# A change to a kernel

A Trainium2 kernel in raw Bass. Each change is traced through the code before it is run; then its result is given, and at the end why.

## The inputs

From the reference program:

~~~python
kernel_name = 'mk_gnn_preln_d2_gnn_r8_32da44'
~~~

The reference program's inputs, by name, type and shape:

~~~text
x: float32 [6250, 64]
src: int32 [200000]
dst: int32 [200000]
edge_attr_64: float32 [200000, 64]
L0_gnn_W: float32 [64, 64]
L0_gnn_b: float32 [64]
L1_gnn_msg_W1: float32 [192, 64]
L1_gnn_msg_b1: float32 [64]
L1_gnn_msg_W2: float32 [64, 64]
L1_gnn_msg_b2: float32 [64]
L1_gnn_upd_W1: float32 [128, 64]
L1_gnn_upd_b1: float32 [64]
L1_gnn_upd_W2: float32 [64, 64]
L1_gnn_upd_b2: float32 [64]
~~~

## The kernel

This version passes the check below. Parts that the changes do not touch are left out, as marked.

~~~python
import concourse.bass as bass
from concourse import mybir
from concourse.alu_op_type import AluOpType as ALU
# ... lines 4 to 10 stand in the diff
    E = src.shape[0]
    P = 128
    NB = 50
    NP = NB * P
    NFULL, NREST = N // P, N % P
    T = 8
    SB = T * P
    NSB = -(-E // SB)
    U = 4
    NIT = NSB // U
    assert NSB % U == 0 and NP >= N + 64
    CH = -(-E // (P * P))
    COLS = CH * P
    W = 64
# ... lines 25 to 30 stand in the diff
    b_dram = nc.dram_tensor("b_rows", (NP, D), f32, kind="Internal").ap()
    cnt_dram = nc.dram_tensor("count_by_node", (NB, P), f32, kind="Internal").ap()
    def wide(ap, axis, n):
        shape = list(ap.shape)
        shape[axis] = n
        return ap.broadcast_to(shape)
    ctx = ExitStack()
    with ctx:
        def sb(name, shape, dt=f32):
            return ctx.enter_context(nc.sbuf_tensor(name, shape, dt))
        def sem(name):
            return ctx.enter_context(nc.semaphore(name))
# ... lines 43 to 49 stand in the diff
        b_l0 = sb("b_l0", [P, D])
        w_ab = sb("w_ab", [P, 2 * D])
        b_msg1 = sb("b_msg1", [P, D])
# ... lines 53 to 56 left out
        raw = sb("raw", [P, CH, P], i32)
        rawf = sb("rawf", [P, CH, P])
        srci = sb("srci", [P, COLS], i32)
        dstf = sb("dstf", [P, COLS])
        rel = sb("rel", [P, NSB, T])
        tmp_e = sb("tmp_e", [P, NSB, T])
        base_fast = sb("base_fast", [P, NSB])
        base = sb("base", [P, NSB])
        base_i = sb("base_i", [1, NSB], i32)
        base_pass = sb("base_pass", [P, NSB])
        bad = sb("bad", [P, 1])
        general = sb("general", [P, 1])
        fast = sb("fast", [P, 1])
        passes_i = sb("passes_i", [1, 1], i32)
        X = sb("X", [P, NB, D])
        H = sb("H", [P, NB + 1, D])
        Y = sb("Y", [P, NB, D])
        Z = sb("Z", [P, NB, D])
        hT = sb("hT", [P, NB * P])
# ... lines 76 to 78 left out
        acc = sb("acc", [D + 1, NP])
        s1 = sb("s1", [P, NB])
# ... lines 81 to 84 left out
        cnt = sb("cnt", [P, NB])
        cntT = sb("cntT", [NB, P])
# ... lines 87 to 101 stand in the diff
        s_x = sem("s_x")
        s_wt = sem("s_wt")
        s_tab = sem("s_tab")
        s_v = sem("s_v")
        s_rawf = sem("s_rawf")
        s_tabT = sem("s_tabT")
        s_srci = sem("s_srci")
# ... lines 109 to 112 left out
        s_bad = sem("s_bad")
        s_badp = sem("s_badp")
        s_mode = sem("s_mode")
# ... lines 116 to 121 left out
        s_tr = sem("s_tr")
        s_trc = sem("s_trc")
        s_mm = sem("s_mm")
        s_mmc = sem("s_mmc")
        s_cntT = sem("s_cntT")
        s_cntTc = sem("s_cntTc")
        s_cntd = sem("s_cntd")
        s_cntr = sem("s_cntr")
        s_gd = sem("s_gd")
        s_abd = sem("s_abd")
        s_stT = sem("s_stT")
        s_stc = sem("s_stc")
        s_gelu_in = sem("s_gelu_in")
        s_gelu = sem("s_gelu")
        s_deg = sem("s_deg")
        s_dsq = sem("s_dsq")
# ... lines 138 to 145 stand in the diff
        s_u2c = sem("s_u2c")
        s_u3 = sem("s_u3")
        s_u3c = sem("s_u3c")
        s_aclr = sem("s_aclr")
# ... lines 150 to 164 stand in the diff
        added = sem("added")
        relu_done = sem("relu_done")
        E_ROWS = E // P - (CH - 1) * P
        E_REST = E - (E // P) * P
        src_v, dst_v = (t[0:(CH - 1) * P * P].rearrange("(c q e) -> q c e", q=P, e=P) for t in (src, dst))
# ... lines 170 to 172 left out
        def for_superblocks(eng, step):
            with eng.Fori(0, NIT - 1) as i:
                for k in range(U):
# ... lines 176 to 181 stand in the diff
            sp.wait_ge(s_pad, 1)
            for n, (view, t) in enumerate(((dst_v, dst), (src_v, src))):
                if n:
                    sp.wait_ge(s_rawf, 1)
                sp.dma_start(raw[:, 0:CH - 1, :], view).then_inc(s_raw[n], 16)
                sp.dma_start(raw[0:E_ROWS, CH - 1, :],
                             t[(CH - 1) * P * P:TAIL].rearrange("(q e) -> q e", e=P)).then_inc(s_raw[n], 16)
# ... lines 189 to 205 left out
            sp.dma_start(src_dram, srci[:, :]).then_inc(s_srcd, 16)
            sp.wait_ge(s_srcd, 16)
            sp.wait_ge(s_cntTc, 1)
            sp.dma_start(cnt_dram, cntT[:, :]).then_inc(s_cntd, 16)
            sp.wait_ge(s_cntd, 16)
            sp.wait_ge(s_acc0, 1)
            sp.dma_start(acc[D:D + 1, :], cnt_dram.rearrange("(a b) p -> a (b p)", a=1)).then_inc(s_cntr, 16)
            sp.wait_ge(s_mmc, NB // T + 1)
# ... lines 214 to 224 stand in the diff
            sp.wait_ge(s_abd, 32)
            def load_superblock(r, s, k, tiles, rest):
                sp.wait_ge(summed[1], r * NSB + s + 1)
                if rest is None:
                    for half in range(2):
                        sp.dma_start(eo[:, k, half * 4:half * 4 + 4, 0:D],
                                     edge_x[bass.ds(s * SB + half * 4 * P, 4 * P), :].rearrange("(t p) d -> p t d", p=P)
# ... lines 232 to 236 left out
                b0 = sp.value_load(base_i[0:1, bass.ds(s, 1)], min_val=0, max_val=NP - W)
# ... lines 238 to 254 left out
            sp.dma_start(out[0:NFULL * P, :].rearrange("(b p) d -> p b d", p=P), Y[:, 0:NFULL, :]).then_inc(s_out, 16)
            sp.dma_start(out[NFULL * P:N, :], Y[0:NREST, NFULL, :]).then_inc(s_out, 16)
            sp.wait_ge(s_out, 32)
            sp.wait_ge(s_cntr, 16)
            sp.wait_ge(s_gd, 16)
# ... lines 260 to 266 stand in the diff
            nc.gpsimd.memset(zeros[:, :], 0.0).then_inc(s_const, 1)
            pool.wait_ge(s_const, 1)
            nc.gpsimd.affine_select(out=ident[:, :], in_=ones[:, :], compare_op=ALU.is_equal, fill=0.0, base=0,
                                    pattern=[[-1, P]], channel_multiplier=1).then_inc(s_const, 1)
            nc.gpsimd.affine_select(out=first_row[:, :], in_=ones[:, :], compare_op=ALU.is_equal, fill=0.0, base=0,
# ... lines 272 to 299 stand in the diff
            def link(ins):
                chain[0] += 1
                ins.then_inc(s_v, 1)
                dve.wait_ge(s_v, chain[0])
            V = nc.vector
# ... lines 305 to 313 stand in the diff
            for c in range(0, CH, 4):
                m = min(4, CH - c)
                dve.wait_ge(s_tabT, c // 4 + 1)
                link(V.tensor_copy(dsti[:, c * P:(c + m) * P], psum[:, c // 4, 0:m * P]))
                link(V.tensor_copy(dstf[:, c * P:(c + m) * P], psum[:, c // 4, 0:m * P]))
            V.memset(s1[:, :], 0.0).then_inc(s_dst_ready, 1)
            link(V.tensor_scalar(dsti[:, :], dsti[:, :], 127, None, ALU.bitwise_and))
            link(V.tensor_copy(dlo, dsti[:, 0:NSB * T]))
# ... lines 322 to 327 stand in the diff
                    cols = bass.ds((2 * i + k) * T, T)
                    V.tensor_tensor(one_lo[:, k, :, :], digit[:, :, :],
                                    wide(dlo_b[:, cols].rearrange("p (c t) -> p c t", c=1), 1, P), ALU.is_equal)
# ... lines 331 to 358 stand in the diff
            dve.wait_ge(s_dsq, 1)
# ... lines 360 to 366 stand in the diff
                link(V.tensor_reduce(s1[:, :], X[:, :, :], AX, ALU.add))
                link(V.tensor_scalar(mean[:, :], s1[:, :], 1.0 / D, None, ALU.mult))
                link(V.tensor_tensor(Y[:, :, :], X[:, :, :], bc(mean), ALU.subtract))
                link(V.tensor_tensor(Z[:, :, :], Y[:, :, :], Y[:, :, :], ALU.mult))
                V.tensor_reduce(s2[:, :], Z[:, :, :], AX, ALU.add).then_inc(s_var[n], 1)
                dve.wait_ge(s_std[n], 1)
                link(V.reciprocal(rstd[:, :], std[:, :]))
                V.scalar_tensor_tensor(H[:, 1:NB + 1, :], Y[:, :, :], 0.0, bc(rstd), ALU.max, ALU.mult).then_inc(s_hready[n], 1)
            def edge_pass_setup(r, layer):
# ... lines 376 to 380 left out
                V.tensor_tensor(rel[:, :, :], dst3, base3, ALU.subtract).then_inc(s_pass[layer], 1)
                dve.wait_ge(s_pass[layer], r + 1)
                dve.sem_inc(s_turn[2], 1)
            s_setup = [None]
            def link_r(ins):
                n, r, s, per = s_setup[0]
                s_setup[0] = (n + 1, r, s, per)
# ... lines 388 to 396 stand in the diff
                m = min(4, NB - c)
                dve.wait_ge(s_tr, c // 4 + 1)
                V.tensor_copy(hT[0:D, c * P:(c + m) * P], psum[0:D, (c // 4) % 2, 0:m * P]).then_inc(s_trc, 1)
            for c in range(0, NB, T):
                m = min(T, NB - c)
                dve.wait_ge(s_mm, c // T + 1)
# ... lines 403 to 420 stand in the diff
                        V.tensor_tensor(msg[:, k % 2, :, :], psum[:, 4 + k % 2, :].rearrange("p (t d) -> p t d", d=D),
                                        rows[:, k, :, :], ALU.add).then_inc(added, 1)
                    def add_sums(i, k, b0):
                        n = r * NSB + i * U + k
                        dve.wait_ge(acc_add[layer], n + 2)
                        dve.wait_ge(summed[layer], n + U + 1)
                        V.tensor_tensor(acc[0:D, bass.ds(b0, W)], acc[0:D, bass.ds(b0, W)], psum[0:D, 6 + k % 2, 0:W],
                                        ALU.add).then_inc(acc_add[layer], 1)
                    def step(i, k, last):
                        b0 = dve.value_load(base_i[0:1, bass.ds(i * U + k, 1)], min_val=0, max_val=NP - W)
                        if not last or k + 3 < U:
                            onehots_of(*ahead(i, k, 3))
                        if layer == 1:
                            add_rows(i, k)
                        add_sums(i, k, b0)
                    if layer == 1:
                        dve.wait_ge(counts_reset[1], r + 1)
                        dve.sem_inc(s_turn[2], 1)
                    for k in range(3):
# ... lines 440 to 474 stand in the diff
                q = c // 512
                dve.wait_ge(s_u1, q + 1)
                V.tensor_copy(hT[0:D, c:c + m], psum[0:D, q % 2, 0:m]).then_inc(s_u1c, 1)
            dve.wait_ge(s_u1, NP // 512 + 1)
            V.memset(acc[D:D + 1, :], 1.0).then_inc(s_one_row, 1)
            for c in range(0, NB, T):
                m = min(T, NB - c)
                dve.wait_ge(s_u3, c // T + 1)
                V.tensor_tensor(Y[:, c:c + m, :], psum[:, 4 + (c // T) % 2, 0:m * D].rearrange("p (b d) -> p b d", d=D),
# ... lines 484 to 496 stand in the diff
            passes = act.value_load(passes_i[0:1, 0:1], min_val=1, max_val=PASSES)
            with act.Fori(0, passes) as r:
                def copy_transposed(i, k, older):
                    n = r * NSB + i * U + k
# ... lines 501 to 509 left out
                def step(i, k, last):
                    if not last or k + 2 < U:
                        copy_transposed(*ahead(i, k, 2), True)
                    relu(i, k)
# ... lines 514 to 516 left out
            act.wait_ge(s_wt, 11 * 16)
            for c in range(0, NP, 512):
                m = min(512, NP - c)
                q = c // 512
                act.wait_ge(s_u2, q + 1)
                nc.scalar.activation(acc[0:D, c:c + m], psum[0:D, 2 + q % 2, 0:m], ACT.Relu, bias=b_upd1[:, :]).then_inc(s_u2c, 1)
# ... lines 523 to 529 stand in the diff
                    ins = TT.transpose(psum[:, c // 4, (c % 4) * P:(c % 4 + 1) * P], rawf[:, c, :], ident[:, :])
                    if c % 4 == 3 or c == CH - 1:
# ... lines 532 to 538 stand in the diff
                for k in range(2):
                    pe.wait_ge(s_oh, 2 * i + k + 1)
                    for t in range(T):
# ... lines 542 to 552 stand in the diff
                c = b // 4
                if b % 4 == 0 and c >= 2:
                    pe.wait_ge(s_trc, c - 1)
                ins = TT.transpose(psum[0:D, c % 2, (b % 4) * P:(b % 4 + 1) * P], H[:, b + 1, :], ident[:, :])
                if b % 4 == 3 or b == NB - 1:
                    ins.then_inc(s_tr, 1)
            pe.wait_ge(s_wt, 11 * 16)
            pe.wait_ge(s_trc, (NB + 3) // 4)
            for b in range(NB):
                c = b // T
                if b % T == 0 and c >= 2:
                    pe.wait_ge(s_mmc, c - 1)
                ins = TT.matmul(psum[:, 2 + c % 2, (b % T) * D:(b % T + 1) * D], hT[0:D, b * P:(b + 1) * P], w_l0[:, :],
                                start=True, stop=True)
                if b % T == T - 1 or b == NB - 1:
                    ins.then_inc(s_mm, 1)
# ... lines 569 to 592 stand in the diff
                if b % T == 0 and c >= 2:
                    pe.wait_ge(s_stc, c)
                ins = TT.transpose(psum[:, c % 2, (b % T) * D:(b % T + 1) * D], acc[0:D, b * P:(b + 1) * P], ident[0:D, 0:D])
                if b % T == T - 1 or b == NB - 1:
                    ins.then_inc(s_stT, 1)
            pe.wait_ge(s_hready[1], 1)
            for b in range(NB):
# ... lines 600 to 602 left out
                ins = TT.transpose(psum[:, c % 2, (b % 4) * P:(b % 4 + 1) * P],
# ... lines 604 to 643 left out
                def step(i, k, last):
                    if not last or k + 2 < U:
                        transpose_edges(*ahead(i, k, 2))
                    if not last or k + 1 < U:
                        edge_and_target_terms(*ahead(i, k, 1))
                    sum_messages(i, k)
# ... lines 650 to 695 left out
~~~

## The check

Each version is built for the chip and then run in the instruction-level simulator with its race detector on. The run must end, and the outputs must be finite and agree with the reference within bounds. A version can fail by a data race, a semaphore race, a deadlock, NaN or inf, wrong values, a read of memory that it has not written, or a refusal by the build. The simulator fills memory that was never written with NaN and refuses most reads of bytes that still belong to an earlier tile.

## Change 1, to the kernel above

~~~diff
--- before.py
+++ after.py
@@ -4,7 +4,7 @@
 from contextlib import ExitStack
 def gnn_two_layers(nc: bass.Bass, x, src, dst, edge_x, l0_w, l0_b, msg_w1, msg_b1, msg_w2, msg_b2,
                    upd_w1, upd_b1, upd_w2, upd_b2, out):
-    f32, i32, bf16 = mybir.dt.float32, mybir.dt.int32, mybir.dt.bfloat16
+    f32, i32, bf16, fp16 = mybir.dt.float32, mybir.dt.int32, mybir.dt.bfloat16, mybir.dt.float16
     ACT = mybir.ActivationFunctionType
     AX = mybir.AxisListType.X
     N, D = x.shape
@@ -25,6 +25,18 @@
     PASSES = -(-N // W)
     HI = 50
     LN_EPS = 1e-5
+    SLOTS = 8
+    HS = -(-N // P)
+    KEYS = HS * SLOTS
+    BT = P // SLOTS
+    NPART = 3
+    BW = 2 * W
+    MB, MS = 10, 8
+    NMIX = 7
+    NCB = NMIX * MB
+    S0 = NCB * BT // T
+    assert S0 + NMIX * MS == NSB and MS % U == 0 and MB % 2 == 0
+    ADDS = MB + MS
     src_dram = nc.dram_tensor("src_by_tile", (P, COLS), i32, kind="Internal").ap()
     g_dram = nc.dram_tensor("g_rows", (NP, D), f32, kind="Internal").ap()
     a_dram = nc.dram_tensor("a_rows", (NP, D), f32, kind="Internal").ap()
@@ -43,7 +55,8 @@
         ident = sb("ident", [P, P])
         first_row = sb("first_row", [P, P])
         ones = sb("ones", [P, P])
-        iota_w = sb("iota_w", [P, W])
+        iota_bw = sb("iota_bw", [P, BW])
+        iota_w = iota_bw[:, 0:W]
         digit = sb("digit", [P, P, T], bf16)
         eps_t = sb("eps_t", [P, 1])
         w_l0 = sb("w_l0", [D, D])
@@ -87,15 +100,31 @@
         dis = sb("dis", [P, NB])
         idx = sb("idx", [P, U, T], i32)
         rows = sb("rows", [P, U, T, D])
-        eo = sb("eo", [P, U, T, 2 * D])
+        work = sb("work", [P, (HS + 1) * NPART * D // 2])
+        gtab = work[:, :].bitcast(bf16).rearrange("p (h k d) -> p h k d", k=NPART, d=D)
+        eo = work[:, 0:U * T * 2 * D].rearrange("p (u t d) -> p u t d", u=U, t=T)
         wb = sb("wb", [P, U, D])
         eoT = sb("eoT", [P, 2, T, P])
+        onehot0 = eoT[:, :, :, :].rearrange("p a t e -> p (a t e)").rearrange("p (u t c) -> p u t c", u=U, t=T)
         msg = sb("msg", [P, 2, T, D])
+        counts = hT[:, 0:HS * P].bitcast(bf16).rearrange("p (a h m) -> p a h m", a=2, h=HS)
+        keys = Z[:, :, :].rearrange("p b d -> p (b d)")[:, 0:BT * KEYS // 2].bitcast(fp16).rearrange("p (t k) -> p t k", t=BT)
+        key_digit = sb("key_digit", [P, KEYS], fp16)
+        key_of = raw[:, :, :].rearrange("p c e -> p (c e)")[:, 0:NSB * T].bitcast(f32)
+        raw_flat = rawf[:, :, :].rearrange("p c e -> p (c e)")
+        src_lo_i = raw_flat[:, 0:NSB * T].bitcast(i32)
+        src_lo = raw_flat[:, 0:NSB * T // 2].bitcast(bf16)
+        expand = rows[:, :, :, :].rearrange("p u t d -> p (u t d)")[:, 0:T * P].rearrange("p (q m) -> p q m", m=P)
+        slot_i = sb("slot_i", [P, 1], i32)
+        slot = sb("slot", [P, 1])
+        slot_node = sb("slot_node", [P, CH * T])
+        slot_tmp = sb("slot_tmp", [P, NCB])
+        part = sb("part", [P, 2, D])
+        slot_oh = sb("slot_oh", [P, 2, BW])
         one_lo = sb("one_lo", [P, 2, P, T], bf16)
         one_hi = sb("one_hi", [P, 2, HI, T], bf16)
         zeros = sb("zeros", [P, P], bf16)
         psum = ctx.enter_context(nc.psum_tensor("psum", [P, 8, 512], f32))
-        wT = hT
         s_const = sem("s_const")
         s_pad = sem("s_pad")
         s_raw = [sem("s_raw_dst"), sem("s_raw_src")]
@@ -138,8 +167,8 @@
         s_dis = sem("s_dis")
         s_acc0 = sem("s_acc0")
         s_wc = sem("s_wc")
-        s_pass = [sem("s_pass0"), sem("s_pass1")]
-        s_pdone = [sem("s_pdone0"), sem("s_pdone1")]
+        s_pass = [sem(f"s_pass{l}") for l in range(3)]
+        s_pdone = [sem(f"s_pdone{l}") for l in range(3)]
         s_u1 = sem("s_u1")
         s_u1c = sem("s_u1c")
         s_u2 = sem("s_u2")
@@ -150,15 +179,23 @@
         s_one_row = sem("s_one_row")
         s_turn = [sem("s_turn_pool"), sem("s_turn_sp"), sem("s_turn_dve"), sem("s_turn_pe")]
         s_out = sem("s_out")
-        idx_in = [[sem(f"idx_in{l}_{k}") for k in range(U)] for l in range(2)]
-        gathered = [[sem(f"gathered{l}_{k}") for k in range(U)] for l in range(2)]
-        rows_free = [sem("rows_free0")]
-        onehot = [sem(f"onehot{l}") for l in range(2)]
-        summed = [sem(f"summed{l}") for l in range(2)]
-        acc_add = [sem(f"acc_add{l}") for l in range(2)]
+        idx_in = [[sem(f"idx_in{l}_{k}") for k in range(U)] for l in range(3)]
+        gathered = [[sem(f"gathered{l}_{k}") for k in range(U)] for l in range(3)]
+        onehot = [sem(f"onehot{l}") for l in range(3)]
+        summed = [sem(f"summed{l}") for l in range(3)]
+        acc_add = [sem(f"acc_add{l}") for l in range(3)]
+        key_ready = sem("key_ready")
+        counted = sem("counted")
+        evacuated = sem("evacuated")
+        multiplied = sem("multiplied")
+        part_ready = sem("part_ready")
+        placed = sem("placed")
+        s_gtab = sem("s_gtab")
+        s_tile0 = sem("s_tile0")
+        s_slots = sem("s_slots")
         e_in = [sem(f"e_in{k}") for k in range(U)]
         b_in = [sem(f"b_in{k}") for k in range(U)]
-        counts_reset = [sem(f"counts_reset{l}") for l in range(2)]
+        counts_reset = [sem(f"counts_reset{l}") for l in range(3)]
         transposed = sem("transposed")
         eoT_ready = sem("eoT_ready")
         pre_done = sem("pre_done")
@@ -176,6 +213,16 @@
                     step(i, k, False)
             for k in range(U):
                 step(NIT - 1, k, True)
+        def mixed_bodies(eng, step):
+            for j in range(MB):
+                step(0, j)
+            with eng.Fori(1, NMIX) as i:
+                for j in range(MB):
+                    step(i, j)
+        def place_gathered(k):
+            return 1 + 2 * k
+        def place_counted(j):
+            return 2 * j if j <= MS else MS + j
         block = ctx.enter_context(nc.Block())
         @block.sync
         def _(sp):
@@ -214,11 +261,16 @@
             sp.dma_start(g_dram.rearrange("(b p) d -> p b d", p=P), Y[:, :, :]).then_inc(s_gd, 16)
             sp.wait_ge(s_mode, 1)
             passes = sp.value_load(passes_i[0:1, 0:1], min_val=1, max_val=PASSES)
-            with sp.Fori(0, passes) as r:
-                with sp.Fori(0, NIT) as i:
-                    for k in range(U):
-                        sp.wait_ge(rows_free[0], r * NSB + i * U + k + 1)
-                        sp.dma_start(idx[:, k, :], src_dram[:, bass.ds((i * U + k) * T, T)]).then_inc(idx_in[0][k], 16)
+            with sp.Fori(0, NMIX) as i:
+                for k in range(MS):
+                    sp.wait_ge(summed[0], i * MS + k + 1)
+                    sp.dma_start(idx[:, k % U, :], src_dram[:, bass.ds((i * MS + k + S0) * T, T)]).then_inc(idx_in[0][k % U], 16)
+            with sp.If(passes > 1):
+                with sp.Fori(0, passes) as r:
+                    with sp.Fori(0, NIT) as i:
+                        for k in range(U):
+                            sp.wait_ge(summed[2], r * NSB + i * U + k + 1)
+                            sp.dma_start(idx[:, k, :], src_dram[:, bass.ds((i * U + k) * T, T)]).then_inc(idx_in[2][k], 16)
             sp.wait_ge(s_mmc, 2 * (NB // T + 1))
             sp.dma_start(a_dram.rearrange("(b p) d -> p b d", p=P), Y[:, :, :]).then_inc(s_abd, 16)
             sp.dma_start(b_dram.rearrange("(b p) d -> p b d", p=P), Z[:, :, :]).then_inc(s_abd, 16)
@@ -260,7 +312,7 @@
         @block.gpsimd
         def _(pool):
             nc.gpsimd.memset(ones[:, :], 1.0).then_inc(s_const, 1)
-            nc.gpsimd.iota(iota_w[:, :], [[1, W]], base=0, channel_multiplier=0,
+            nc.gpsimd.iota(iota_bw[:, :], [[1, BW]], base=0, channel_multiplier=0,
                            allow_small_or_imprecise_dtypes=True).then_inc(s_const, 1)
             nc.gpsimd.iota(digit[:, :, :], [[1, P], [0, T]], base=0, channel_multiplier=0,
                            allow_small_or_imprecise_dtypes=True).then_inc(s_const, 1)
@@ -272,28 +324,42 @@
                                     pattern=[[0, P]], channel_multiplier=1).then_inc(s_const, 1)
             nc.gpsimd.memset(base_pass[:, :], 0.0).then_inc(s_const, 1)
             nc.gpsimd.memset(eps_t[:, :], LN_EPS).then_inc(s_const, 1)
+            nc.gpsimd.iota(key_digit[:, :], [[1, KEYS]], base=0, channel_multiplier=0,
+                           allow_small_or_imprecise_dtypes=True).then_inc(s_const, 1)
+            nc.gpsimd.iota(slot_i[:, :], [[0, 1]], base=0, channel_multiplier=1).then_inc(s_const, 1)
+            nc.gpsimd.memset(expand, 1.0).then_inc(s_const, 1)
+            pool.wait_ge(s_const, 11)
+            nc.gpsimd.affine_select(out=expand.rearrange("p q (j s) -> p q j s", s=SLOTS),
+                                    in_=expand.rearrange("p q (j s) -> p q j s", s=SLOTS),
+                                    compare_op=ALU.is_equal, fill=0.0, base=0,
+                                    pattern=[[-BT, T], [-1, BT], [0, SLOTS]], channel_multiplier=1).then_inc(s_const, 1)
             pool.wait_ge(s_mode, 1)
             passes = pool.value_load(passes_i[0:1, 0:1], min_val=1, max_val=PASSES)
-            for layer, table in ((0, g_dram), (1, a_dram)):
-                if layer == 0:
-                    pool.wait_ge(s_gd, 16)
-                else:
-                    pool.wait_ge(s_abd, 32)
-                used = (summed[0], added)[layer]
-                pool.sem_inc(counts_reset[layer], 1)
+            def gather(ring, k, visit, table):
+                pool.wait_ge(idx_in[ring][k], 16 * visit)
+                pool.sem_inc(s_turn[0], 1)
+                for t in range(T):
+                    pool.indirect_dma_start(out=rows[:, k, t, :], out_offset=None, in_=table,
+                                            in_offset=bass.IndirectOffsetOnAxis(ap=idx[:, k, t:t + 1], axis=0)
+                                            ).then_inc(gathered[ring][k], 16)
+            def gather_passes(ring, used, table):
+                pool.sem_inc(counts_reset[ring], 1)
                 with pool.Fori(0, passes) as r:
                     with pool.Fori(0, NIT) as i:
                         for k in range(U):
-                            pool.wait_ge(idx_in[layer][k], 16 * (r * NIT + i + 1))
-                            pool.sem_inc(s_turn[0], 1)
-                            for t in range(T):
-                                pool.indirect_dma_start(out=rows[:, k, t, :], out_offset=None, in_=table,
-                                                        in_offset=bass.IndirectOffsetOnAxis(ap=idx[:, k, t:t + 1], axis=0)
-                                                        ).then_inc(gathered[layer][k], 16)
+                            gather(ring, k, r * NIT + i + 1, table)
                     pool.wait_ge(used, (r + 1) * NSB + U)
                     pool.sem_inc(s_turn[0], 1)
-                    pool.inc_swdge_sem(gathered[layer], [16 * T * NIT] * U, mode="sub")
-                    pool.sem_inc(counts_reset[layer], 1)
+                    pool.inc_swdge_sem(gathered[ring], [16 * T * NIT] * U, mode="sub")
+                    pool.sem_inc(counts_reset[ring], 1)
+            pool.wait_ge(s_gd, 16)
+            with pool.Fori(0, NMIX) as i:
+                for k in range(MS):
+                    gather(0, k % U, i * (MS // U) + k // U + 1, g_dram)
+            with pool.If(passes > 1):
+                gather_passes(2, summed[2], g_dram)
+            pool.wait_ge(s_abd, 32)
+            gather_passes(1, added, a_dram)
         @block.vector
         def _(dve):
             chain = [0]
@@ -305,9 +371,8 @@
             V.memset(raw[:, CH - 1, :], -1000).then_inc(s_pad, 1)
             V.memset(X[:, :, :], 0.0).then_inc(s_pad, 1)
             link(V.memset(H[:, :, :], 0.0))
-            link(V.memset(acc[:, :], 0.0))
-            V.memset(eo[:, :, :, :], 0.0).then_inc(s_acc0, 1)
-            dve.wait_ge(s_const, 8)
+            V.memset(acc[:, :], 0.0).then_inc(s_acc0, 1)
+            dve.wait_ge(s_const, 12)
             dve.wait_ge(s_raw[0], 48)
             link(V.tensor_copy(rawf[:, :, :], raw[:, :, :]))
             V.memset(raw[:, CH - 1, :], 0).then_inc(s_rawf, 1)
@@ -322,6 +387,36 @@
             link(V.tensor_tensor(dhi, dstf[:, 0:NSB * T], dlo, ALU.subtract))
             link(V.tensor_scalar(dhi_b, dhi, 1.0 / P, None, ALU.mult))
             link(V.tensor_copy(dlo_b, dlo))
+            link(V.tensor_scalar(slot_i[:, :], slot_i[:, :], SLOTS - 1, None, ALU.bitwise_and))
+            link(V.tensor_copy(slot[:, :], slot_i[:, :]))
+            link(V.memset(bad[:, :], 0.0))
+            def count_bad(t, ap, limit, op, valid=None):
+                link(V.tensor_scalar(t, ap, limit, None, op))
+                if valid is not None:
+                    link(V.scalar_tensor_tensor(t, valid, 0.0, t, ALU.is_ge, ALU.mult))
+                link(V.tensor_reduce(general[:, :], t, AX, ALU.add))
+                link(V.tensor_tensor(bad[:, :], bad[:, :], general[:, :], ALU.add))
+            rel2 = rel[:, :, :].rearrange("p s t -> p (s t)")
+            tmp2 = tmp_e[:, :, :].rearrange("p s t -> p (s t)")
+            dst2 = dstf[:, 0:NSB * T]
+            dve.wait_ge(s_tile0, 1)
+            link(V.tensor_tensor(rel2, dst2, psum[:, 0:4, :].rearrange("p a e -> p (a e)")[:, 0:NSB * T], ALU.subtract))
+            count_bad(tmp2, rel2, float(SLOTS), ALU.is_ge)
+            count_bad(tmp2, rel2, 0.0, ALU.is_lt, valid=dst2)
+            dve.wait_ge(s_raw[1], 48)
+            dve.wait_ge(s_slots, 1)
+            V.tensor_copy(rawf[:, :, :], raw[:, :, :]).then_inc(s_rawf, 1)
+            for c in range(0, CH, 4):
+                m = min(4, CH - c)
+                dve.wait_ge(s_tabT, (CH + 3) // 4 + c // 4 + 1)
+                ins = V.tensor_copy(srci[:, c * P:(c + m) * P], psum[:, c // 4, 0:m * P])
+            ins.then_inc(s_srci, 1)
+            dve.wait_ge(s_srci, 1)
+            link(V.tensor_scalar(src_lo_i, srci[:, 0:NSB * T], P - 1, None, ALU.bitwise_and))
+            link(V.tensor_copy(tmp2, src_lo_i))
+            link(V.tensor_tensor(key_of, srci[:, 0:NSB * T], tmp2, ALU.subtract))
+            link(V.tensor_copy(src_lo, tmp2))
+            link(V.scalar_tensor_tensor(key_of, key_of, float(SLOTS) / P, rel2, ALU.mult, ALU.add))
             with dve.Fori(0, NSB // 2) as i:
                 for k in range(2):
                     dve.wait_ge(s_hfree, 2 * i + k + 1)
@@ -331,28 +426,30 @@
                     last = V.tensor_tensor(one_hi[:, k, :, :], digit[:, 0:HI, :],
                                            wide(dhi_b[:, cols].rearrange("p (c t) -> p c t", c=1), 1, HI), ALU.is_equal)
                     last.then_inc(s_oh, 1)
-            dve.wait_ge(s_raw[1], 48)
-            V.tensor_copy(rawf[:, :, :], raw[:, :, :]).then_inc(s_rawf, 1)
-            for c in range(0, CH, 4):
-                m = min(4, CH - c)
-                dve.wait_ge(s_tabT, (CH + 3) // 4 + c // 4 + 1)
-                ins = V.tensor_copy(srci[:, c * P:(c + m) * P], psum[:, c // 4, 0:m * P])
-            ins.then_inc(s_srci, 1)
             dve.wait_ge(s_basep, 1)
             link(V.tensor_copy(base_fast[:, :], psum[:, 5, 0:NSB]))
             dst3 = dstf[:, 0:NSB * T].rearrange("p (s t) -> p s t", t=T)
             fast3 = wide(base_fast[:, :].rearrange("p (s t) -> p s t", t=1), 2, T)
             link(V.tensor_tensor(rel[:, :, :], dst3, fast3, ALU.subtract))
-            link(V.tensor_scalar(tmp_e[:, :, :], rel[:, :, :], float(W), None, ALU.is_ge))
-            link(V.tensor_reduce(bad[:, :], tmp_e[:, :, :], mybir.AxisListType.XY, ALU.add))
-            link(V.tensor_scalar(tmp_e[:, :, :], rel[:, :, :], 0.0, None, ALU.is_lt))
-            link(V.scalar_tensor_tensor(tmp_e[:, :, :], dst3, 0.0, tmp_e[:, :, :], ALU.is_ge, ALU.mult))
-            link(V.tensor_reduce(general[:, :], tmp_e[:, :, :], mybir.AxisListType.XY, ALU.add))
-            V.tensor_tensor(bad[:, :], bad[:, :], general[:, :], ALU.add).then_inc(s_bad, 1)
+            count_bad(tmp2, rel2, float(W), ALU.is_ge)
+            count_bad(tmp2, rel2, 0.0, ALU.is_lt, valid=dst2)
+            node3 = slot_node[:, :].rearrange("p (c q) -> p c q", q=T)
+            link(V.tensor_copy(node3, psum[:, 5, 256:256 + CH * T].rearrange("p (q c) -> p c q", q=T)))
+            link(V.tensor_scalar(slot_node[:, :], slot_node[:, :], slot[:, :], None, ALU.add))
+            block_base = base_fast[:, :].rearrange("p (b two) -> p b two", two=2)[:, 0:NCB, 0]
+            link(V.tensor_tensor(slot_node[:, 0:NCB], slot_node[:, 0:NCB], block_base, ALU.subtract))
+            count_bad(slot_tmp[:, :], slot_node[:, 0:NCB], float(BW), ALU.is_ge)
+            count_bad(slot_tmp[:, :], slot_node[:, 0:NCB], 0.0, ALU.is_lt)
+            V.memset(s1[:, :], 0.0).then_inc(s_bad, 1)
             dve.wait_ge(s_badp, 1)
             link(V.tensor_scalar(general[:, :], psum[:, 6, 0:1], 0.5, None, ALU.is_ge))
             link(V.tensor_scalar(fast[:, :], general[:, :], -1.0, 1.0, ALU.mult, ALU.add))
+            for t in (slot_node[:, 0:NCB], rel2):
+                link(V.tensor_scalar(t, t, 1000.0, fast[:, :], ALU.add, ALU.mult))
+                link(V.tensor_scalar(t, t, -1000.0, None, ALU.add))
+            link(V.tensor_copy(base_i[:, :], base_fast[0:1, :]))
             V.tensor_scalar(passes_i[:, :], general[0:1, :], float(PASSES - 1), 1.0, ALU.mult, ALU.add).then_inc(s_mode, 1)
+            dve.wait_ge(s_mode, 1)
             dve.wait_ge(s_hist, 1)
             link(V.tensor_copy(cnt[:, :], psum[:, 4, 0:NB]))
             V.tensor_scalar(s2[:, :], cnt[:, :], 1.0, None, ALU.add).then_inc(s_deg, 1)
@@ -360,7 +457,7 @@
             V.reciprocal(dis[:, :], std[:, :]).then_inc(s_dis, 1)
             dve.wait_ge(s_dis, 1)
             dve.wait_ge(s_cntT, 1)
-            V.tensor_copy(cntT[:, :], psum[0:NB, 5, 0:P]).then_inc(s_cntTc, 1)
+            V.tensor_copy(cntT[:, :], psum[0:NB, 7, 0:P]).then_inc(s_cntTc, 1)
             def bc(t):
                 return wide(t[:, :].rearrange("p (b d) -> p b d", d=1), 2, D)
             def layer_norm_relu(n):
@@ -388,9 +485,8 @@
                 ins.then_inc(s, 1)
                 dve.wait_ge(s, r * per + n + 1)
             def window_onehots(s, out_slot):
-                return V.tensor_tensor(out_slot[:, :, D:2 * D], wide(iota_w[:, :].rearrange("p (t c) -> p t c", t=1), 1, T),
+                return V.tensor_tensor(out_slot, wide(iota_w.rearrange("p (t c) -> p t c", t=1), 1, T),
                                        wide(rel2[:, bass.ds(s * T, T)].rearrange("p (t c) -> p t c", c=1), 2, W), ALU.is_equal)
-            rel2 = rel[:, :, :].rearrange("p s t -> p (s t)")
             dve.wait_ge(s_x, 32)
             layer_norm_relu(0)
             for c in range(0, NB, 4):
@@ -403,18 +499,70 @@
                 g3 = wide(dis[:, c:c + m].rearrange("p (b d) -> p b d", d=1), 2, D)
                 V.tensor_tensor(Y[:, c:c + m, :], psum[:, 2 + (c // T) % 2, 0:m * D].rearrange("p (b d) -> p b d", d=D), g3,
                                 ALU.mult).then_inc(s_mmc, 1)
+            dve.wait_ge(s_mmc, (NB + T - 1) // T)
+            link(V.tensor_copy(gtab[:, :, 0, :], Y[:, :, :]))
+            link(V.tensor_tensor(Z[:, :, :], Y[:, :, :], gtab[:, :, 0, :], ALU.subtract))
+            link(V.tensor_copy(gtab[:, :, 1, :], Z[:, :, :]))
+            link(V.tensor_tensor(Z[:, :, :], Z[:, :, :], gtab[:, :, 1, :], ALU.subtract))
+            V.tensor_copy(gtab[:, :, 2, :], Z[:, :, :]).then_inc(s_gtab, 1)
+            dve.wait_ge(s_gtab, 1)
             passes = dve.value_load(passes_i[0:1, 0:1], min_val=1, max_val=PASSES)
-            for layer in range(2):
-                if layer == 1:
-                    link(V.memset(base_pass[:, :], 0.0))
-                    link(V.memset(acc[0:D, :], 0.0))
+            def count_onehots(i, j, g):
+                tile = i * MB * BT + j * BT + g * T
+                dve.wait_ge(counted, tile + T)
+                V.tensor_tensor(one_lo[:, g, :, :], digit[:, :, :],
+                                wide(src_lo[:, bass.ds(tile, T)].rearrange("p (c t) -> p c t", c=1), 1, P), ALU.is_equal)
+                for t in range(T):
+                    V.tensor_scalar(keys[:, g * T + t, :], key_digit[:, :], key_of[:, bass.ds(tile + t, 1)], None,
+                                    ALU.is_equal).then_inc(key_ready, 1)
+            def slot_sums(i, j):
+                V.tensor_scalar(slot_oh[:, j % 2, :], iota_bw[:, :], slot_node[:, bass.ds(i * MB + j - 2, 1)], None, ALU.is_equal)
+                dve.wait_ge(multiplied, i * MB + j + 1)
+                V.tensor_reduce(part[:, j % 2, :], psum[:, 4 + j % 2, 0:NPART * D].rearrange("p (k d) -> p d k", d=D), AX,
+                                ALU.add).then_inc(part_ready, 1)
+            def add_counted(i, j, b0):
+                dve.wait_ge(placed, i * MB + j - 1)
+                dve.wait_ge(acc_add[0], i * ADDS + place_counted(j) + 1)
+                V.tensor_tensor(acc[0:D, bass.ds(b0, BW)], acc[0:D, bass.ds(b0, BW)], psum[0:D, 6, 0:BW],
+                                ALU.add).then_inc(acc_add[0], 1)
+            def mixed_step(i, j):
+                started = not isinstance(i, int) or i * MB + j >= 2
+                if started:
+                    b0 = dve.value_load(base_i[0:1, bass.ds((i * MB + j - 2) * 2, 1)], min_val=0, max_val=NP - BW)
+                if 1 <= j <= MS:
+                    g0 = dve.value_load(base_i[0:1, bass.ds(i * MS + j - 1 + S0, 1)], min_val=0, max_val=NP - W)
+                if j < MS:
+                    dve.wait_ge(summed[0], i * MS + j + 1)
+                    window_onehots(i * MS + j + S0, onehot0[:, j % U]).then_inc(onehot[0], 1)
+                count_onehots(i, j, 0)
+                if started:
+                    slot_sums(i, j)
+                count_onehots(i, j, 1)
+                if 1 <= j <= MS:
+                    dve.wait_ge(summed[0], i * MS + j - 1 + U + 1)
+                    dve.wait_ge(acc_add[0], i * ADDS + place_gathered(j - 1) + 1)
+                    V.tensor_tensor(acc[0:D, bass.ds(g0, W)], acc[0:D, bass.ds(g0, W)], psum[0:D, 7, 0:W],
+                                    ALU.add).then_inc(acc_add[0], 1)
+                if started:
+                    add_counted(i, j, b0)
+                else:
+                    dve.wait_ge(acc_add[0], place_counted(j) + 1)
+                    dve.sem_inc(acc_add[0], 1)
+            mixed_bodies(dve, mixed_step)
+            for j in range(2):
+                b0 = dve.value_load(base_i[0:1, (NCB + j - 2) * 2:(NCB + j - 2) * 2 + 1], min_val=0, max_val=NP - BW)
+                slot_sums(NMIX, j)
+                add_counted(NMIX, j, b0)
+            dve.wait_ge(acc_add[0], NMIX * ADDS + 3)
+            def edge_passes(layer):
                 with dve.Fori(0, passes) as r:
                     s_setup[0] = (0, r, s_pdone[layer], 4)
                     edge_pass_setup(r, layer)
                     def onehots_of(i, k):
                         n = r * NSB + i * U + k
                         dve.wait_ge(summed[layer], n + 1)
-                        window_onehots(i * U + k, eo[:, k]).then_inc(onehot[layer], 1)
+                        out_slot = eo[:, k, :, D:2 * D] if layer == 1 else onehot0[:, k]
+                        window_onehots(i * U + k, out_slot).then_inc(onehot[layer], 1)
                     def add_rows(i, k):
                         dve.wait_ge(gathered[1][k], 16 * T * (i + 1))
                         dve.wait_ge(pre_done, r * NSB + i * U + k + 1)
@@ -440,35 +588,39 @@
                         onehots_of(0, k)
                     for_superblocks(dve, step)
                 dve.wait_ge(acc_add[layer], passes * NSB + 2)
-                link(V.memset(s1[:, :], 0.0))
-                if layer == 0:
-                    V.memset(s1[:, :], 0.0).then_inc(s_stc, 1)
-                    for c in range(0, NB, T):
-                        m = min(T, NB - c)
-                        dve.wait_ge(s_stT, c // T + 1)
-                        V.tensor_tensor(Z[:, c:c + m, :], psum[:, (c // T) % 2, 0:m * D].rearrange("p (b d) -> p b d", d=D),
-                                        Y[:, c:c + m, :], ALU.add).then_inc(s_stc, 1)
-                    link(V.tensor_tensor(X[:, :, :], X[:, :, :], H[:, 1:NB + 1, :], ALU.add))
-                    dve.wait_ge(s_stc, (NB + T - 1) // T + 1)
-                    link(V.tensor_tensor(Z[:, :, :], Z[:, :, :], bc(dis), ALU.mult))
-                    dve.wait_ge(s_wt, 11 * 16)
-                    b3 = wide(b_l0[:, :].rearrange("p (b d) -> p b d", b=1), 1, NB)
-                    V.tensor_tensor(Z[:, :, :], Z[:, :, :], b3, ALU.add).then_inc(s_gelu_in, 1)
-                    dve.wait_ge(s_gelu, 1)
-                    link(V.tensor_tensor(X[:, :, :], X[:, :, :], Z[:, :, :], ALU.add))
-                    layer_norm_relu(1)
-                    for c in range(0, NB, 4):
-                        m = min(4, NB - c)
-                        dve.wait_ge(s_tr, (NB + 3) // 4 + c // 4 + 1)
-                        V.tensor_copy(hT[D:2 * D, c * P:(c + m) * P], psum[D:2 * D, (c // 4) % 2, 0:m * P]).then_inc(s_trc, 1)
-                    for c in range(0, NB, T):
-                        m = min(T, NB - c)
-                        dve.wait_ge(s_mm, (NB + T - 1) // T + c // T + 1)
-                        j = 2 + 2 * ((c // T) % 2)
-                        ps3 = psum[:, j:j + 2, :].rearrange("p a (b d) -> p (a b) d", d=2 * D)[:, 0:m, :]
-                        V.tensor_copy(Y[:, c:c + m, :], ps3[:, :, 0:D])
-                        b1 = wide(b_msg1[:, :].rearrange("p (b d) -> p b d", b=1), 1, m)
-                        V.tensor_tensor(Z[:, c:c + m, :], ps3[:, :, D:2 * D], b1, ALU.add).then_inc(s_mmc, 1)
+                dve.sem_inc(s_turn[2], 1)
+            with dve.If(passes > 1):
+                edge_passes(2)
+            link(V.memset(base_pass[:, :], 0.0))
+            V.memset(s1[:, :], 0.0).then_inc(s_stc, 1)
+            for c in range(0, NB, T):
+                m = min(T, NB - c)
+                dve.wait_ge(s_stT, c // T + 1)
+                V.tensor_tensor(Z[:, c:c + m, :], psum[:, (c // T) % 2, 0:m * D].rearrange("p (b d) -> p b d", d=D),
+                                Y[:, c:c + m, :], ALU.add).then_inc(s_stc, 1)
+            link(V.tensor_tensor(X[:, :, :], X[:, :, :], H[:, 1:NB + 1, :], ALU.add))
+            dve.wait_ge(s_stc, (NB + T - 1) // T + 1)
+            link(V.tensor_tensor(Z[:, :, :], Z[:, :, :], bc(dis), ALU.mult))
+            dve.wait_ge(s_wt, 11 * 16)
+            b3 = wide(b_l0[:, :].rearrange("p (b d) -> p b d", b=1), 1, NB)
+            V.tensor_tensor(Z[:, :, :], Z[:, :, :], b3, ALU.add).then_inc(s_gelu_in, 1)
+            dve.wait_ge(s_gelu, 1)
+            link(V.tensor_tensor(X[:, :, :], X[:, :, :], Z[:, :, :], ALU.add))
+            layer_norm_relu(1)
+            for c in range(0, NB, 4):
+                m = min(4, NB - c)
+                dve.wait_ge(s_tr, (NB + 3) // 4 + c // 4 + 1)
+                V.tensor_copy(hT[D:2 * D, c * P:(c + m) * P], psum[D:2 * D, (c // 4) % 2, 0:m * P]).then_inc(s_trc, 1)
+            for c in range(0, NB, T):
+                m = min(T, NB - c)
+                dve.wait_ge(s_mm, (NB + T - 1) // T + c // T + 1)
+                j = 2 + 2 * ((c // T) % 2)
+                ps3 = psum[:, j:j + 2, :].rearrange("p a (b d) -> p (a b) d", d=2 * D)[:, 0:m, :]
+                V.tensor_copy(Y[:, c:c + m, :], ps3[:, :, 0:D])
+                b1 = wide(b_msg1[:, :].rearrange("p (b d) -> p b d", b=1), 1, m)
+                V.tensor_tensor(Z[:, c:c + m, :], ps3[:, :, D:2 * D], b1, ALU.add).then_inc(s_mmc, 1)
+            link(V.memset(acc[0:D, :], 0.0))
+            edge_passes(1)
             V.memset(s1[:, :], 0.0).then_inc(s_aclr, 1)
             for c in range(0, NP, 512):
                 m = min(512, NP - c)
@@ -484,13 +636,21 @@
                                 X[:, c:c + m, :], ALU.add).then_inc(s_u3c, 1)
         @block.scalar
         def _(act):
-            act.wait_ge(s_const, 8)
+            act.wait_ge(s_const, 12)
             def sqrt_var(n):
                 act.wait_ge(s_var[n], 1)
                 nc.scalar.activation(std[:, :], s2[:, :], ACT.Sqrt, bias=eps_t[:, :], scale=1.0 / D).then_inc(s_std[n], 1)
             act.wait_ge(s_deg, 1)
             nc.scalar.activation(std[:, :], s2[:, :], ACT.Sqrt).then_inc(s_dsq, 1)
             sqrt_var(0)
+            def evacuate(i, j):
+                act.wait_ge(multiplied, i * MB + j + 1)
+                for t in range(BT):
+                    act.wait_ge(counted, i * MB * BT + j * BT + t + 1 + BT)
+                    nc.scalar.activation(counts[:, j % 2, :, t * SLOTS:(t + 1) * SLOTS],
+                                         psum[:, t % 4, 0:KEYS].rearrange("p (h m) -> p h m", m=SLOTS), ACT.Copy
+                                         ).then_inc(evacuated, 1)
+            mixed_bodies(act, evacuate)
             act.wait_ge(s_gelu_in, 1)
             nc.scalar.activation(Z[:, :, :], Z[:, :, :], ACT.Gelu).then_inc(s_gelu, 1)
             sqrt_var(1)
@@ -523,7 +683,7 @@
         @block.tensor
         def _(pe):
             TT = nc.tensor
-            pe.wait_ge(s_const, 8)
+            pe.wait_ge(s_const, 12)
             def index_transposes(n):
                 pe.wait_ge(s_rawf, n + 1)
                 for c in range(CH):
@@ -532,7 +692,15 @@
                         ins.then_inc(s_tabT, 1)
             index_transposes(0)
             pe.wait_ge(s_dst_ready, 1)
+            for c in range(0, NSB * T, 512):
+                m = min(512, NSB * T - c)
+                ins = TT.matmul(psum[:, c // 512, 0:m], first_row[:, :], dstf[:, c:c + m], start=True, stop=True)
+            ins.then_inc(s_tile0, 1)
             TT.matmul(psum[:, 5, 0:NSB], first_row[:, :], dstf[:, 0:NSB * T:T], start=True, stop=True).then_inc(s_basep, 1)
+            for q in range(T):
+                ins = TT.matmul(psum[:, 5, 256 + q * CH:256 + (q + 1) * CH], expand[:, q, :], rawf[:, :, 0], start=True, stop=True)
+            ins.then_inc(s_slots, 1)
+            index_transposes(1)
             TT.matmul(psum[:, 4, 0:HI], zeros[:, :], zeros[:, 0:HI], start=True, stop=False)
             pe.sem_inc(s_hfree, 2)
             with pe.Fori(0, NSB // 2) as i:
@@ -542,11 +710,10 @@
                         ins = TT.matmul(psum[:, 4, 0:HI], one_lo[:, k, :, t], one_hi[:, k, :, t], start=False, stop=False)
                     ins.then_inc(s_hfree, 1)
             TT.matmul(psum[:, 4, 0:HI], zeros[:, :], zeros[:, 0:HI], start=False, stop=True).then_inc(s_hist, 1)
-            index_transposes(1)
             pe.wait_ge(s_bad, 1)
             TT.matmul(psum[:, 6, 0:1], ones[:, :], bad[:, :], start=True, stop=True).then_inc(s_badp, 1)
             pe.wait_ge(s_dis, 1)
-            TT.transpose(psum[0:NB, 5, 0:P], cnt[:, :], ident[:, :]).then_inc(s_cntT, 1)
+            TT.transpose(psum[0:NB, 7, 0:P], cnt[:, :], ident[:, :]).then_inc(s_cntT, 1)
             pe.wait_ge(s_hready[0], 1)
             pe.wait_ge(s_srci, 1)
             for b in range(NB):
@@ -569,24 +736,68 @@
             passes = pe.value_load(passes_i[0:1, 0:1], min_val=1, max_val=PASSES)
             pe.wait_ge(s_mmc, (NB + T - 1) // T)
             pe.wait_ge(s_acc0, 1)
-            pe.sem_inc(summed[0], U)
-            pe.sem_inc(rows_free[0], U)
-            pe.sem_inc(acc_add[0], 2)
-            with pe.Fori(0, passes) as r:
-                pe.wait_ge(counts_reset[0], r + 1)
-                pe.sem_inc(s_turn[3], 1)
-                with pe.Fori(0, NIT) as i:
-                    for k in range(U):
-                        n = r * NSB + i * U + k
-                        pe.wait_ge(onehot[0], n + 1)
-                        pe.wait_ge(gathered[0][k], 16 * T * (i + 1))
-                        pe.wait_ge(acc_add[0], n + 1)
-                        for t in range(T):
-                            ins = TT.matmul(psum[0:D, 6 + k % 2, 0:W], rows[:, k, t, :], eo[:, k, t, D:2 * D],
-                                            start=(t == 0), stop=(t == T - 1))
-                        ins.then_inc(summed[0], 1)
-                        pe.wait_ge(summed[0], n + U + 1)
-                        pe.sem_inc(rows_free[0], 1)
+            pe.wait_ge(s_gtab, 1)
+            for credited, n in ((counted, BT), (evacuated, 4), (multiplied, 2), (part_ready, 2), (summed[0], U), (acc_add[0], 1)):
+                pe.sem_inc(credited, n)
+            def multiply(i, j, q, of):
+                if q == 0:
+                    pe.wait_ge(evacuated, (i * MB + j) * BT + 4)
+                    pe.wait_ge(part_ready, i * MB + j)
+                for h in range(q * HS // of, (q + 1) * HS // of):
+                    ins = TT.matmul(psum[:, 4 + (j + 1) % 2, 0:NPART * D], counts[:, (j + 1) % 2, h, :],
+                                    gtab[:, h, :, :].rearrange("p k d -> p (k d)"), start=(h == 0), stop=(h == HS - 1))
+                if q == of - 1:
+                    ins.then_inc(multiplied, 1)
+            def place(i, j):
+                pe.wait_ge(part_ready, i * MB + j + 1)
+                if not isinstance(i, int) or i * MB + j >= 3:
+                    pe.wait_ge(acc_add[0], i * ADDS + (place_counted(j - 1) + 2 if j else 1))
+                TT.matmul(psum[0:D, 6, 0:BW], part[:, j % 2, :], slot_oh[:, j % 2, :], start=True, stop=True).then_inc(placed, 1)
+            def sum_gathered(i, k):
+                pe.wait_ge(onehot[0], i * MS + k + 1)
+                pe.wait_ge(gathered[0][k % U], 16 * T * (i * (MS // U) + k // U + 1))
+                if k >= 1:
+                    pe.wait_ge(acc_add[0], i * ADDS + place_gathered(k - 1) + 2)
+                elif not isinstance(i, int):
+                    pe.wait_ge(acc_add[0], i * ADDS + (place_gathered(MS - 1) + 2 - ADDS))
+                for t in range(T):
+                    ins = TT.matmul(psum[0:D, 7, 0:W], rows[:, k % U, t, :], onehot0[:, k % U, t, :],
+                                    start=(t == 0), stop=(t == T - 1))
+                ins.then_inc(summed[0], 1)
+            def mixed_step(i, j):
+                first = isinstance(i, int) and i * MB + j
+                for t in range(BT):
+                    tile = i * MB * BT + j * BT + t
+                    pe.wait_ge(key_ready, tile + 1)
+                    pe.wait_ge(evacuated, tile + 1)
+                    TT.matmul(psum[:, t % 4, 0:KEYS], one_lo[:, t // T, :, t % T], keys[:, t, :],
+                              start=True, stop=True).then_inc(counted, 1)
+                    if t >= 2 and (not isinstance(i, int) or first >= 1):
+                        multiply(i, j, t - 2, BT - 2)
+                    if t == 4 and (not isinstance(i, int) or first >= 2):
+                        place(i, j)
+                if j < MS:
+                    sum_gathered(i, j)
+            mixed_bodies(pe, mixed_step)
+            multiply(NMIX, 0, 0, 1)
+            place(NMIX, 0)
+            place(NMIX, 1)
+            with pe.If(passes > 1):
+                pe.sem_inc(summed[2], U)
+                pe.sem_inc(acc_add[2], 2)
+                with pe.Fori(0, passes) as r:
+                    pe.wait_ge(counts_reset[2], r + 1)
+                    pe.sem_inc(s_turn[3], 1)
+                    with pe.Fori(0, NIT) as i:
+                        for k in range(U):
+                            n = r * NSB + i * U + k
+                            pe.wait_ge(onehot[2], n + 1)
+                            pe.wait_ge(gathered[2][k], 16 * T * (i + 1))
+                            pe.wait_ge(acc_add[2], n + 1)
+                            for t in range(T):
+                                ins = TT.matmul(psum[0:D, 6 + k % 2, 0:W], rows[:, k, t, :], onehot0[:, k, t, :],
+                                                start=(t == 0), stop=(t == T - 1))
+                            ins.then_inc(summed[2], 1)
             pe.wait_ge(s_stc, 1)
             for b in range(NB):
                 c = b // T
~~~

### Trace

1. The diff, hunk by hunk.
   - fp16 and the mixed constants: SLOTS, HS, KEYS, BT=16, BW=128, MB=10, MS=8, NMIX=7, NCB=70, S0=140, ADDS=18.
   - iota_w becomes a slice of iota_bw. `work` holds gtab and eo. Views are laid over eoT, hT, Z, raw, rawf and rows. wT goes.
   - Semaphore lists grow to three rings, and key_ready, counted, evacuated, multiplied, part_ready, placed and others are new.
   - `mixed_bodies`, `place_gathered` and `place_counted` are added.
   - SP: index loads for ring 0, with ring 2 under an If.
   - Pool: four more constants, and gathers for the rings.
   - DVE: the eo clear is gone, tile and slot checks are new, src transposes move before the histogram, cntT moves to bank 7, gtab is split, the mixed loop and a two-step tail are added.
   - ACT: evacuation of banks 0-3.
   - PE: s_tile0, s_slots, count, multiply, place and gather sums, with ring 2 under an If.

2. Sizes. The assertion gives NSB = 140 + 56 = 196. `V.tensor_copy(gtab[:, :, 0, :], Y[:, :, :])` needs HS + 1 = 50, so HS = 49 and KEYS = 392. D is 64. keys need 16*392/2 = 3136 words of Z's 3200. eo needs 4096 of work's 4800. onehot0 needs 4*8*64 = 2048, exactly eoT. counts needs 49*128 words of hT's 6400. All fit.

3. Are the new constants ready? s_const was 8. key_digit, slot_i, the expand memset and its affine_select add 4, and consumers wait for 12. The select waits for 11, the full count before it. This closes.

4. Can raw and rawf be overwritten too early? The slot matmuls read rawf, and DVE waits `s_slots` before copying src into it. PE transposes it after s_rawf = 2, and DVE waits the s_tabT counts before writing src_lo_i. raw was read by that same copy, which PE observed. Both aliases are ordered.

5. Banks 0-3 hold the tile bases. DVE subtracts them from dst after `s_tile0`. PE reuses them in `index_transposes(1)` only after s_rawf = 2, which DVE sends after that read. Bank 5 holds the window bases at 0:196 and the slots at 256:360, read after both matmul groups. Each is a start matmul on its own columns. The Trainium skill's PSUM page says such a start clears bits and not data, so the earlier columns survive.

6. Removing the eo clear: could NaN enter? Later layer-1 loads refill slots, and slot 3 has held full edge rows before superblock 195. The remains are finite and meet one-hot zeros.

7. cntT in bank 7: could the first gather sum hit it while DVE reads? SP waits s_cntTc, then s_cntr's predecessors, then issues the Y store. Pool waits s_gd, and PE waits gathered[0]. Ordered.

8. The count pipeline. Credits: counted 16, evacuated 4, multiplied 2, part_ready 2, summed[0] 4, acc_add[0] 1. Tile 16 of DVE waits counted >= 24, meaning tiles 0-7 are done, so keys and one_lo slot 0 are free. PE tile 4 waits evacuated >= 5, meaning tile 0 has left bank 0. ACT block 2 waits multiplied >= 3, meaning block 0 was multiplied. multiply at step 3 waits part_ready >= 3, meaning block 0 left bank 4. The h ranges of q = 0..13 cover 0..48. All close.

9. Placement. At step 2 DVE waits multiplied >= 3, reduces block 0, and part_ready becomes 3. PE's place waits 3 and placed becomes 1. add_counted waits placed >= 1. Step 3's place waits acc_add >= place_counted(2)+2 = 6.

10. acc_add[0] in body 0, by hand. Start 1.
   - j=0: no gathered add; the else branch waits place_counted(0)+1 = 1 and makes 2.
   - j=1: gathered 0 waits 2 and makes 3; counted waits 3 and makes 4.
   - j=2: gathered waits 4, makes 5; counted waits 5, makes 6.
   - j=8: gathered waits 16, makes 17; counted waits 17, makes 18.
   - j=9: place_counted = 17, waits 18, makes 19.
   So a body adds 18. Body 1 starts at 19, as its first wait 18+0+1 asks. PE's first gather sum in body 1 waits 18+15+2-18 = 17, reached at j=8 of body 0. The steady loop balances.

11. The tail. After seven bodies acc_add[0] = 1 + 126 = 127. PE runs `multiply(NMIX, 0, 0, 1)`: evacuated needs 1124 = 4 + 1120, and part_ready needs 70 = 2 + 68. multiplied becomes 72. DVE j=0: slot_sums(7,0) needs multiplied 71; part_ready 71. PE place(7,0) needs acc_add >= 127 and makes placed 69. add_counted(7,0) needs placed >= 69 and acc_add >= 126+0+1 = 127; it makes 128.

12. DVE j=1: slot_sums(7,1) needs multiplied 72 and makes part_ready 72. PE place(7,1) needs acc_add >= 126+0+2 = 128, satisfied, and placed becomes 70. Then `add_counted(NMIX, 1, b0)` executes `dve.wait_ge(acc_add[0], i * ADDS + place_counted(j) + 1)` with place_counted(1) = 2, so the wait is for 126+2+1 = 129. The value is 128. In the loop, the missing count comes from the gathered add between counted 0 and counted 1, but the tail has none.

13. Does another line supply it? The increments of acc_add[0] are PE's single credit of 1, the gathered adds, the counted adds, and the two sem_inc calls in body 0. All 56 gathered adds are already in the 126. The only later increment is the one on the very instruction behind the wait. The final `dve.wait_ge(acc_add[0], NMIX * ADDS + 3)` also wants 129, the value after that add, which confirms that the count before it is 128. DVE stops there on every schedule.

14. Others behind it: PE reaches `pe.wait_ge(s_stc, 1)`, ACT waits s_gelu_in, SP waits s_mmc 14 and Pool waits s_abd. If general mode applied, ring 2 would stop on DVE as well. No engine can free DVE.

15. Weighing. The space total and the left-out alias lines cannot be formed fully, and a bf16 by fp16 matmul is a small build risk that the Trainium skill does not speak to. The visible orderings close. The certain fault is the tail wait for 129 at value 128, so a hang is forecast.

Verdict before the run: it deadlocks (chance of passing: 4 in 100).

### Result

The version deadlocked.

~~~text
DeadlockException: Deadlock detected!
simulate(): machine quiescent with 43 timeline(s) still parked — deadlock:
  core 0 I-250: parked on SemWait { wait: SyncWait { sync_type: semaphore, id: 130, ant_name: Some("s_mmc"), wait_mode: sem_ge_imm, wait_value: Some(14), wait_reg: None }, receive_overhead_ns: 0 }
  core 0 I-5522: parked on SemWait { wait: SyncWait { sync_type: semaphore, id: 139, ant_name: Some("s_gelu_in"), wait_mode: sem_ge_imm, wait_value: Some(1), wait_reg: None }, receive_overhead_ns: 8 }
  core 0 I-8642: parked on SemWait { wait: SyncWait { sync_type: semaphore, id: 138, ant_name: Some("s_stc"), wait_mode: sem_ge_imm, wait_value: Some(1), wait_reg: None }, receive_overhead_ns: 29 }
[cut]
~~~

## Trying a fix

Steps 12 and 13 found this fault: the tail's second add waits acc_add[0] for 129 at 128. The printed parks, s_stc at 1, s_gelu_in at 1 and s_mmc at 14, are the waiters step 14 names; the cut message shows no acc_add[0] line. The tail call must drop the absent gathered add.

~~~diff
--- before.py
+++ after.py
@@ -521,7 +521,7 @@
                 V.tensor_reduce(part[:, j % 2, :], psum[:, 4 + j % 2, 0:NPART * D].rearrange("p (k d) -> p d k", d=D), AX,
                                 ALU.add).then_inc(part_ready, 1)
-            def add_counted(i, j, b0):
+            def add_counted(i, j, b0, absent=0):
                 dve.wait_ge(placed, i * MB + j - 1)
-                dve.wait_ge(acc_add[0], i * ADDS + place_counted(j) + 1)
+                dve.wait_ge(acc_add[0], i * ADDS + place_counted(j) - absent + 1)
                 V.tensor_tensor(acc[0:D, bass.ds(b0, BW)], acc[0:D, bass.ds(b0, BW)], psum[0:D, 6, 0:BW],
                                 ALU.add).then_inc(acc_add[0], 1)
@@ -553,5 +553,5 @@
                 b0 = dve.value_load(base_i[0:1, (NCB + j - 2) * 2:(NCB + j - 2) * 2 + 1], min_val=0, max_val=NP - BW)
                 slot_sums(NMIX, j)
-                add_counted(NMIX, j, b0)
+                add_counted(NMIX, j, b0, j)
             dve.wait_ge(acc_add[0], NMIX * ADDS + 3)
             def edge_passes(layer):
~~~

The tail waits become 127 and 128, the values standing there, and the adds make 128 and 129, so the final wait for 129 and PE's wait for 128 in place(NMIX, 1) still fit. The loop passes no fourth argument and is unchanged. What remains is code the hang kept from running: layer 1 over the work and eoT aliases, and the numerical comparison. Visible orderings there close, so passing is likely. Chance of passing: 77 in 100.

The patched version passed the check.

The pass confirms that both tail adds and the final wait for 129 are met, and that the code reached behind them runs clean in the simulator; it was not run on a chip. It does not show that ring 2, under `passes > 1`, was entered. The patch cures the fault: the second add still follows the first and the loop's waits are unchanged. Nothing is given up, and the run met no other wait that needs mending.

## Why change 1 failed

A wait holds for good when every increment that could reach its count lies behind it; the code's own count shows this. Before the change one kind of add fed `acc_add[0]`, one per superblock, and `dve.wait_ge(acc_add[layer], n + 2)` counted those and PE's starting credit of 2. A chip would hang too (not run); the Trainium skill's page on debugging hangs lists unsatisfiable semaphore waits as a cause.

The trace in hindsight. Step 12 decided it, and step 13 closed off every other source of the count. Steps 10 and 11 hold on a recount: 1 + 7*18 = 127, `multiplied` 2+69+1 = 72, `part_ready` 2+68 = 70 before the tail. Step 14 named the followers rightly. Step 15 left open the space total and the matmul of a bf16 by an fp16 operand; the failing version reached simulation, so the build accepted both. Step 6's argument about stale `eo` contents lies beyond the hang, and only the patched version's run speaks to it, in the simulator. Step 15's left-out alias lines did not carry the verdict.

To carry over. When a software pipeline gives the tail of a loop the same wait formula as its body, recount the semaphore with only the increments that the tail really makes, down to the last trip. A formula that reserves places for a second kind of add asks too much where that add no longer runs.
